# A change to a kernel

A Trainium2 kernel in raw Bass. Each change is traced through the code before it is run; then its result is given, and at the end why.

## The inputs

From the reference program:

~~~python
kernel_name = 'mk_audio_tower_d1_tok_audfeat512_r4_853c15'
~~~

The reference program's inputs, by name, type and shape:

~~~text
x: float32 [8, 64, 1000]
L0_tok_W1: float32 [202, 808]
L0_tok_b1: float32 [808]
L0_tok_W2: float32 [808, 128]
L0_tok_b2: float32 [128]
L0_attn_A: float32 [32, 32]
L0_attn_B: float32 [32, 128]
L0_attn_C: float32 [128, 32]
L0_attn_D: float32 [128]
L0_attn_log_dt: float32 [128]
L0_attn_W_out: float32 [128, 128]
L0_attn_b_out: float32 [128]
L0_ffn_Wuz: float32 [256, 128]
L0_ffn_buz: float32 [256]
L0_ffn_Wwz: float32 [256, 256]
L0_ffn_bwz: float32 [256]
L0_ffn_Wur: float32 [256, 128]
L0_ffn_bur: float32 [256]
L0_ffn_Wwr: float32 [256, 256]
L0_ffn_bwr: float32 [256]
L0_ffn_Wu: float32 [256, 128]
L0_ffn_bu: float32 [256]
L0_ffn_Ww: float32 [256, 256]
L0_ffn_bw: float32 [256]
L0_ffn_Wo: float32 [128, 256]
L0_ffn_bo: float32 [128]
~~~

## The kernel

This version passes the check below. Parts that the changes do not touch are left out, as marked.

~~~python
from contextlib import ExitStack
import concourse.bass as bass
from concourse import mybir
ALU = mybir.AluOpType
ACT = mybir.ActivationFunctionType
F32 = mybir.dt.float32
BF16 = mybir.dt.bfloat16
F16 = mybir.dt.float16
U32 = mybir.dt.uint32
AX = mybir.AxisListType.X
HALF_PI = 1.5707963267948966
TINY = 1e-30
TINY_POWER = 1e-34
EPS = 1e-5
NEWTON = 40
WARM = 26
EARLY = 8
XT_PIECE, SKIP_PIECE = 4, 6
SQRT_PIECE, ATAN_PIECE = 4, 2
SCAN_FROM = 5, 4
WEIGHTS_AT = {(5, 4): 0, (5, 5): 1, (5, 6): 2, (6, 0): 3, (6, 1): 4}
WEIGHT_BANKS = (1, 2, 1, 2, 1)
W_SCALE = 2.0 ** 8
H_SCALE = 2.0 ** 14
A_SCALE = 2.0 ** 4
S_SCALE = A_SCALE * H_SCALE
G_SCALE = W_SCALE * H_SCALE
W_CLAMP = 60000.0
OUT_AT, NORM_AT, TRANSPOSE_AT, LOGIT_AT, GATES_AT = 2, 4, 5, 6, 7
RESULT_AT = 8
SEED_AT = 1
GATE_BANKS = 3, 1, 4, 5
BITS_AT, SEEDS_AT, INPUTS_AT = 3, (3, 4), 5
SPECTRA_LATE = 2
W1_ROWS = 96
LAST_ROWS_AT = 2
def audio_tower(nc, x, W1, b1, W2, b2, A, Bm, C, D, log_dt, W_out, b_out,
                Wuz, buz, Wwz, bwz, Wur, bur, Wwr, bwr, Wu, bu, Ww, bw, Wo, bo, dft, out):
    NB, NC, LEN = x.shape
    KP = dft.shape[0]
    PATCH = 2 * KP
    NS = LEN // PATCH
    NF = PATCH // 2 + 1
    T = NC * NS
    NT = T * NB
    HID = W1.shape[1]
    DM = W2.shape[1]
    N = A.shape[0]
    H = Wwz.shape[0]
    KH = H // 128
    CH = 16
    CT = CH * NB
    NCH = T // CH
    MC = -(-HID // 128)
    ML = HID - 128 * (MC - 1)
    NP = 4
    CP = NC // NP
    PT = CP * NS * NB
    HT = PT // 2
    QS = (-(-PT // CT) + 1) // 2, (PT // CT) // 2
    NG = 2 * NP
    GM = QS[0] * CT
    S0 = -(-NS // 2)
    NCOPY = 128 // N
    SF = 2 * CH
    assert CT == 128 and DM == 128 and KH == 2 and CP * NB == 128 and PT % CT == 0 and HT <= 512 and H == 256 and N == 32
    with ExitStack() as ctx:
        def sb(name, shape, dt=F32):
            return ctx.enter_context(nc.sbuf_tensor(name, shape, dt))
        def sem(name):
            return ctx.enter_context(nc.semaphore(name))
# ... lines 72 to 106 left out
        h1 = sb("h1", [128, QS[0], DM])
        h1b = sb("h1b", [128, QS[0], DM])
        stats = sb("stats", [128, QS[0], 6])
        mv = sb("mv", [128, QS[0], 2])
        var_eps = sb("var_eps", [128, QS[0]])
        rstd = sb("rstd", [128, QS[0]])
        xln = sb("xln", [128, QS[0], DM])
        xlnT = sb("xlnT", [128, NT])
        hres = sb("hres", [128, NT])
        Wout_sb = sb("Wout_sb", [128, DM])
        WoutT = sb("WoutT", [128, DM])
        WDT = sb("WDT", [128, DM])
        C_sb = sb("C_sb", [DM, N])
        WCT = sb("WCT", [128, DM])
        Dcol = sb("Dcol", [DM, 1])
        A_sb = sb("A_sb", [N, N])
        AT = sb("AT", [N, N])
        B_sb = sb("B_sb", [N, DM])
        dtrow = sb("dtrow", [1, DM])
        dtsum = sb("dtsum", [1, 1])
        dtcol = sb("dtcol", [128, 1])
        negdt = sb("negdt", [128, 1])
        Mt = sb("Mt", [N, 2, N])
        sq = sb("sq", [N, N])
        sqsum = sb("sqsum", [N, 1])
        scale0 = sb("scale0", [N, 1])
        eye = sb("eye", [128, N])
        step_w = sb("step_w", [128, 128])
        Xn = sb("Xn", [128, N])
        DY = sb("DY", [128, 128])
        AbarT = sb("AbarT", [128, NCOPY, N])
        eye_s = sb("eye_s", [N, N])
        copies = sb("copies", [128, NCOPY, N])
        a_clamped = sb("a_clamped", [128, 128])
        a_rest = sb("a_rest", [128, 128])
        a_stack = sb("a_stack", [128, 128], F16)
        BbarT = sb("BbarT", [DM, NCOPY, N])
        states = sb("states", [128, CT])
        s_stack = sb("s_stack", [128, NB], F16)
        wnat = sb("wnat", [128, 3, KH, H])
        wunat = sb("wunat", [128, 3, KH, DM])
        wonat = sb("wonat", [DM, H])
        wT = sb("wT", [128, 3, KH * H])
        wres = sb("wres", [128, 3, KH * H])
        w_first = sb("w_first", [128, 3, KH, H], F16)
        w_rest = sb("w_rest", [128, 2, 3, KH, H], BF16)
        WuT = sb("WuT", [128, 3 * KH, 128])
        WoT = sb("WoT", [128, KH, DM])
        h2 = sb("h2", [128, DM])
        stats2 = sb("stats2", [128, 6])
        mv2 = sb("mv2", [128, 2])
        vare2 = sb("vare2", [128, 1])
        rstd2 = sb("rstd2", [128, 1])
        x2 = sb("x2", [128, DM])
        x2T = sb("x2T", [128, CT])
        zeros = sb("zeros", [128, CT])
        SW = KH * NB
        tanh_r = sb("tanh_r", [128, SW])
        tanh_z = sb("tanh_z", [128, SW])
        zgate = sb("zgate", [128, SW])
        coef = sb("coef", [128, SW, 2])
        addend = sb("addend", [128, SW, 2])
        h_hi = sb("h_hi", [128, SW, 2], F16)
        h_lo = sb("h_lo", [128, SW], F16)
        hseq = sb("hseq", [128, CH, SW, 2])
        rh = sb("rh", [128, SW])
        rh_hi = sb("rh_hi", [128, SW], F16)
        rh_lo = sb("rh_lo", [128, SW], F16)
        hchunk = sb("hchunk", [128, KH, CH, NB])
        logit = sb("logit", [128, DM])
        tanh_o = sb("tanh_o", [128, DM])
        res = sb("res", [128, DM])
        ps = ctx.enter_context(nc.psum_tensor("ps", [128, 8, 512], F32))
        def bank(i, p=128, w=512):
            return ps[0:p, i, 0:w]
        def ps_patT(k, g, h):
            return bank(k + (4 if (g, h) == (0, 1) else 0), KP - 1 if k else KP + 1)
        def ps_re(g, h):
            return bank(6 if (g, h) == (0, 1) else 2, NF, HT)
        def ps_im(g, h):
            return bank(7 if (g, h) == (0, 1) else 3, NF, HT)
        ps_hid = [bank(4), bank(5)]
        ps_out, ps_row = bank(6), bank(7)
        ps_rz = [bank(b).rearrange("p (q m t b) -> p q m t b", q=2, m=KH, t=CH) for b in GATE_BANKS[0:2]]
        ps_c = [bank(b, 128, KH * CT).rearrange("p (m t b) -> p m t b", m=KH, t=CH) for b in GATE_BANKS[2:4]]
        def gate_columns(g, c):
            return ps_c[c % 2] if g == 2 else ps_rz[g][:, c % 2]
        ps_s = bank(0, 128, 2 * CT).rearrange("p (q k b) -> p q k b", q=2, k=CH)
        ps_a = bank(1, 128, 128)
        ps_p = bank(2, 128, CT)
        ps_o = bank(7, 128, DM)
        x_in = [sem(f"x_in{g}") for g in range(NP)]
# ... lines 199 to 259 left out
        s_psum = sem("s_psum")
        s_done = sem("s_done")
        a_psum = sem("a_psum")
        ast_done = sem("ast_done")
        shi_done = sem("shi_done")
        slo_done = sem("slo_done")
        p_psum = sem("p_psum")
        h2_done = sem("h2_done")
        st2_done = sem("st2_done")
# ... lines 269 to 274 left out
        x2T_done = sem("x2T_done")
# ... lines 276 to 297 left out
        def tile(t, g):
            return t[:, PT * g:PT * (g + 1)]
        def half_of(t, h):
            return t[:, h * HT:(h + 1) * HT]
        def patches(h):
            s0, s1 = (0, S0) if h == 0 else (S0, NS)
            return s0, s1, slice(128 * s0, 128 * s1)
        def group(n):
            return PT * (n // 2) + (n % 2) * GM, QS[n % 2]
        def msize(m):
            return 128 if m < MC - 1 else ML
        def gate_cols(m):
            return slice(m * NB, (m + 1) * NB)
        HALVES = 2 * NEWTON
        def blocked(n, m, slot):
# ... lines 313 to 335 left out
        def newton_bank(i):
            at = [key[0] for key, j in SLOTS.items() if j == i]
            b = 3 if i < EARLY else 2 if at[0] % 2 else 7
            return bank(b, 128, N), bank(b, 128, 2 * N)
        OUT_T = out.rearrange("b t d -> t b d")
# ... lines 341 to 351 left out
        def patch_columns(tile, h):
            s0, s1, _ = patches(h)
            return tile.rearrange("p (c s b) -> p s b c", s=NS, b=NB)[:, s0:s1]
        def psum_columns(tile, h):
            s0, s1, cols = patches(h)
            return tile[:, 0:cols.stop - cols.start].rearrange("p (s b c) -> p s b c", b=NB, c=CP)
        def even_odd(eng, ops, g):
            xs = x_sb[:, g, :].rearrange("p (s n) -> p s n", s=NS)
            eng.wait_ge(x_in[g], 16 if g else 32)
            ops.tensor_copy(even[:, g, :, 0:KP + 1:KP], xs[:, :, 0:KP + 1:KP])
            ops.tensor_tensor(even[:, g, :, 1:KP], xs[:, :, 1:KP], xs[:, :, 2 * KP - 1:KP:-1], ALU.add)
            return ops.tensor_tensor(odd[:, g], xs[:, :, 1:KP], xs[:, :, 2 * KP - 1:KP:-1],
                                     ALU.subtract).then_inc(parts_done[g], 1)
        def scan(v, dst):
            return v.tensor_tensor_scan(out=dst, data0=coef[:].rearrange("p s i -> p (s i)"),
                                        data1=addend[:].rearrange("p s i -> p (s i)"), initial=0.0,
                                        op0=ALU.mult, op1=ALU.add)
        block = ctx.enter_context(nc.Block())
        @block.sync
        def _(sp):
            def load(g):
                sp.dma_start(x_sb[:, g, :], x[:, CP * g:CP * (g + 1), :]).then_inc(x_in[g], 16)
            sp.dma_start(x_sb[0:64, 0, :], x[0:NB // 2, 0:CP, :]).then_inc(x_in[0], 16)
            sp.dma_start(cos_sb[0:KP], dft[:, 0, 0, :]).then_inc(dft_in, 16)
            sp.dma_start(cos_sb[KP:KP + 1], dft[0:1, 1, 0, :]).then_inc(dft_in, 16)
            sp.dma_start(sin_sb[:], dft[1:KP, 0, 1, :]).then_inc(dft_in, 16)
            load(1)
            sp.dma_start(B_sb[:], Bm).then_inc(ssm_in, 16)
            sp.dma_start(C_sb[:], C).then_inc(ssm_in, 16)
            sp.dma_start(Dcol[:], D.rearrange("(d a) -> d a", a=1)).then_inc(ssm_in, 16)
            sp.dma_start(Wout_sb[:], W_out).then_inc(ssm_in, 16)
            for i, v in enumerate((b2, b_out, bo)):
                sp.dma_start(vec_rows[:, i, :], v.rearrange("(a d) -> a d", a=1)).then_inc(ssm_in, 16)
            for p0, p1 in ((0, W1_ROWS), (W1_ROWS, NF)):
                sp.dma_start(W1_sb[p0:p1], W1.rearrange("(k p) h -> p k h", p=NF)[p0:p1]).then_inc(w1_in, 16)
            sp.dma_start(W2_sb[:, 0:MC - 1, :],
                         W2[0:128 * (MC - 1), :].rearrange("(m p) d -> p m d", p=128)).then_inc(w2_in, 16)
            sp.dma_start(W2_sb[0:ML, MC - 1, :], W2[128 * (MC - 1):HID, :]).then_inc(w2_in, 16)
            for g in range(2, NP):
                load(g)
            for g, (w, u) in enumerate(((Wwr, Wur), (Wwz, Wuz), (Ww, Wu))):
                sp.dma_start(wnat[:, g, :, :], w.rearrange("(m p) k -> p m k", p=128)).then_inc(gru_in, 16)
                sp.dma_start(wunat[:, g, :, :], u.rearrange("(m p) k -> p m k", p=128)).then_inc(gru_in, 16)
            sp.dma_start(wonat[:], Wo).then_inc(gru_in, 16)
            def store(c):
                sp.wait_ge(res_done, c + 1)
                sp.dma_start(OUT_T[bass.ds(c * CH, CH)], res[:]).then_inc(out_dma, 16)
            for c in range(NCH):
                store(c)
            sp.wait_ge(out_dma, 16 * NCH)
        @block.gpsimd
        def _(pool):
            pool.memset(ident[:], 0.0).then_inc(su_pool, 1)
            pool.memset(bias_rows[:], 0.0).then_inc(su_pool, 1)
            pool.wait_ge(su_pool, 2)
            pool.affine_select(out=ident[:], in_=ident[:], compare_op=ALU.not_equal, fill=1.0, base=0,
                               pattern=[[-1, 128]], channel_multiplier=1).then_inc(consts, 1)
            pool.memset(ones_row[:], 1.0).then_inc(consts, 1)
            pool.memset(ones_sq[:], 1.0).then_inc(consts, 1)
            pool.memset(expo_ln[:], -0.5).then_inc(consts, 1)
            for z in (Xn[:], DY[:], step_w[:], AbarT[:].rearrange("p c n -> p (c n)"), states[:]):
                pool.memset(z, 0.0).then_inc(consts, 1)
            pool.memset(coef[:].rearrange("p a n -> p (a n)"), 0.0).then_inc(consts, 1)
            pool.memset(addend[:].rearrange("p a n -> p (a n)"), 0.0).then_inc(consts, 1)
            pool.memset(hseq[:].rearrange("p a b n -> p (a b n)"), 0.0).then_inc(consts, 1)
            pool.memset(h_hi[:].rearrange("p a n -> p (a n)"), 0.0).then_inc(consts, 1)
            pool.memset(h_lo[:], 0.0).then_inc(consts, 1)
            pool.memset(zeros[:], 0.0).then_inc(consts, 1)
            pool.memset(WCT[:], 0.0).then_inc(consts, 1)
            pool.wait_ge(consts, 1)
            pool.tensor_copy(ident_bf[:], ident[:]).then_inc(bf_ident, 1)
            pool.tensor_copy(eye[:], ident[:, 0:N]).then_inc(bf_ident, 1)
            pool.wait_ge(consts, 16)
            pool.tensor_copy(Xn[0:N, :], ident[0:N, 0:N]).then_inc(bf_ident, 1)
            pool.tensor_scalar(step_w[0:N, 0:N], ident[0:N, 0:N], 2.0, None, ALU.mult).then_inc(bf_ident, 1)
            pool.tensor_scalar(eye_s[:], ident[0:N, 0:N], S_SCALE, None, ALU.mult).then_inc(bf_ident, 1)
            for i in range(NCOPY):
                pool.tensor_copy(copies[:, i, :], ident[:, 0:N]).then_inc(bf_ident, 1)
            pool.dma_start(bias_rows[0:MC - 1, :],
                           b1[0:128 * (MC - 1)].rearrange("(m p) -> m p", p=128)).then_inc(rows_in, 16)
            pool.dma_start(bias_rows[MC - 1:MC, 0:ML],
                           b1[128 * (MC - 1):HID].rearrange("(m p) -> m p", m=1)).then_inc(rows_in, 16)
            for i, v in enumerate((bur, buz, bu, bwr, bwz, bw)):
                r = MC + KH * i
                pool.dma_start(bias_rows[r:r + KH, :],
                               v.rearrange("(m p) -> m p", p=128)).then_inc(rows_in, 16)
            def tangent(g):
                for h in range(2):
                    v = half_of(absim[:, g, :], h)
                    pool.wait_ge(rden_done, 2 * g + h + 1)
                    pool.wait_ge(absim_done, 2 * g + h + 1)
                    pool.tensor_tensor(v, v, half_of(rdenom, h), ALU.mult).then_inc(tang_done, 1)
            def fold(g):
                for h in range(2):
                    pool.wait_ge(atan_done, 2 * g + h + 1)
                    pool.tensor_tensor(half_of(neghalf[:, g, :], h), half_of(absim[:, g, :], h),
                                       half_of(neghalf[:, g, :], h), ALU.subtract).then_inc(fold_done, 1)
            def tok_head(n):
# ... lines 450 to 460 left out
            def post(c):
                pool.wait_ge(mv2_done, c + 1)
                pool.sem_inc(pool_passed, 1)
                pool.tensor_scalar(vare2[:], mv2[:, 1:2], EPS, None, ALU.add).then_inc(ve2_done, 1)
                pool.wait_ge(ve2_done, c + 1)
                pool.tensor_tensor(rstd2[:], vare2[:], expo_ln[:, 0:1], ALU.pow).then_inc(rstd2_done, 1)
                pool.tensor_scalar(hres[:, bass.ds(c * DM, DM)], h2[:], 0.5, None, ALU.add).then_inc(h2_stored, 1)
# ... lines 468 to 475 left out
            def body(c, first, last):
                if not first:
                    copy_states(c - 1, 1)
                if not last:
                    post(c + 1)
                if not first:
                    pool.wait_ge(o_psum, c)
                copy_states(c, 0)
# ... lines 484 to 508 left out
        def _(act):
            a = nc.scalar
            act.dma_start(x_sb[64:128, 0, :], x[NB // 2:NB, 0:CP, :]).then_inc(x_in[0], 16)
            act.dma_start(dtrow[:], log_dt.rearrange("(a d) -> a d", a=1)).then_inc(dt_in, 16)
            act.dma_start(A_sb[:], A).then_inc(a_in, 16)
            def copy_patches(g, h):
                act.wait_ge(patT_psum, 2 * g + h + 1)
                if g and h == 0:
                    act.wait_ge(spec_psum, 2 * g)
                a.activation(patch_columns(evenT[:], h), psum_columns(ps_patT(0, g, h), h),
                             ACT.Copy).then_inc(patT0_copied, 1)
            def abs_re(g, h):
                act.wait_ge(spec_psum, 2 * g + h + 1)
                if g and h == 0:
                    act.wait_ge(ang_done, g)
                a.activation(absre[:, h * HT:(h + 1) * HT], ps_re(g, h), ACT.Abs).then_inc(absre_done, 1)
            def square_re(g, h):
                act.wait_ge(absre_done, 2 * g + h + 1)
                a.activation(half_of(re2, h), half_of(absre, h), ACT.Square).then_inc(re2_im2, 1)
            def square_im(g, h):
                act.wait_ge(im_read, 2 * g + h + 1)
                a.activation(half_of(im2, h), half_of(imag[:, g, :], h), ACT.Square).then_inc(re2_im2, 1)
            def abs_im(g, h):
                a.activation(half_of(absim[:, g, :], h), half_of(imag[:, g, :], h), ACT.Abs).then_inc(absim_done, 1)
            def magnitude(g, h):
                act.wait_ge(power_done, 2 * g + h + 1)
                a.activation(half_of(tile(magT, g), h), half_of(power, h), ACT.Sqrt).then_inc(mag_done, 1)
            def arctangent(g, h):
                v = half_of(absim[:, g, :], h)
                act.wait_ge(tang_done, 2 * g + h + 1)
                a.activation(v, v, ACT.Arctan).then_inc(atan_done, 1)
            def load_table(i, f):
                a.activation(spare[:, i:i + 1], ones_row[:, 0:1], f)
            def newton(i):
                ps_nt, ps_nx = newton_bank(i)
                if i % 2 == 0:
                    act.wait_ge(nt_psum, i // 2 + 1)
                    a.activation(DY[0:N, 0:N], ps_nt[0:N, :], ACT.Copy).then_inc(dn_done, 1)
                else:
                    act.wait_ge(nx_psum, i // 2 + 1)
                    a.activation(Xn[N:2 * N, :], ps_nx[N:2 * N, 0:N], ACT.Copy).then_inc(xy_done, 1)
                    a.activation(DY[0:N, N:2 * N], ps_nx[0:N, N:2 * N], ACT.Copy).then_inc(xy_done, 1)
            act.wait_ge(dt_in, 16)
            a.activation(dtrow[:], dtrow[:], ACT.Exp).then_inc(su_act, 1)
            act.wait_ge(consts, 16)
            load_table(0, ACT.Sqrt)
            act.wait_ge(su_pe, 1)
            a.activation(dtcol[:], bank(5)[:, 0:1], ACT.Copy, scale=1.0 / DM).then_inc(su_act, 1)
            for h in range(2):
                copy_patches(0, h)
            for h in range(2):
                abs_re(0, h)
                square_re(0, h)
                square_im(0, h)
                abs_im(0, h)
                if h == 0:
                    magnitude(0, 0)
            newton(0)
            magnitude(0, 1)
            newton(1)
            load_table(1, ACT.Arctan)
            newton(2)
            act.wait_ge(su_pe, 3)
            a.activation(WoutT[:], bank(5)[:, 0:128], ACT.Copy).then_inc(su_act, 1)
            a.activation(b2_bc[:], bank(2)[:, 0:DM], ACT.Copy)
            a.activation(bout_bc[:], bank(2)[:, DM:2 * DM], ACT.Copy).then_inc(su_act, 1)
            a.activation(bo_bc[:], bank(2)[:, 2 * DM:3 * DM], ACT.Copy).then_inc(su_act, 1)
            newton(3)
            arctangent(0, 0)
            copy_patches(1, 0)
            newton(4)
            arctangent(0, 1)
            load_table(2, ACT.Gelu)
            newton(5)
            act.wait_ge(bias_psum, 1)
            a.activation(biasT[:], bank(4)[:, 0:32], ACT.Copy).then_inc(su_act, 1)
            for i in range(6, EARLY):
                newton(i)
            def ssm_tanh(c, k):
                act.wait_ge(s_psum, CH * c + k + 1)
                a.activation(states[:, k * NB:(k + 1) * NB], ps_s[:, c % 2, k, :],
                             ACT.Tanh, scale=1.0 / S_SCALE).then_inc(s_done, 1)
            def ssm_high(c, k):
                act.wait_ge(s_done, CH * c + k + 1)
                a.activation(s_stack[:], states[:, k * NB:(k + 1) * NB], ACT.Copy,
                             scale=H_SCALE).then_inc(shi_done, 1)
            def copy_weights(i):
                act.wait_ge(su_pe, 4 + i)
                if i < 3:
                    a.activation(wT[:, i, :], bank(WEIGHT_BANKS[i]), ACT.Copy,
                                 scale=W_SCALE * (0.5 if i == 2 else 1.0)).then_inc(wT_done, 1)
                elif i == 3:
                    a.activation(WuT[:, 0:4, :].rearrange("p a d -> p (a d)"), bank(WEIGHT_BANKS[3]), ACT.Copy,
                                 scale=G_SCALE).then_inc(wT_done, 1)
                else:
                    b = WEIGHT_BANKS[4]
                    a.activation(WuT[:, 4:6, :].rearrange("p a d -> p (a d)"), ps[:, b, 0:256], ACT.Copy,
                                 scale=G_SCALE)
                    a.activation(WoT[:].rearrange("p a d -> p (a d)"), ps[:, b, 256:512], ACT.Copy,
                                 scale=1.0 / H_SCALE).then_inc(wT_done, 1)
            def copy_xT(n):
                t0, nq = group(n)
                act.wait_ge(xT_psum, n + 1)
                a.activation(xlnT[:, t0:t0 + nq * CT], ps_row[:, 0:nq * CT], ACT.Copy).then_inc(xT_copied, 1)
            def copy_x2T(c):
                act.wait_ge(x2T_psum, c + 1)
                a.activation(x2T[:], ps_p, ACT.Copy).then_inc(x2T_done, 1)
            def seed_gate(c, i):
                g, m = i // KH, i % KH
                a.activation(gate_columns(g, c)[:, m].rearrange("p t b -> p (t b)"), zeros[:],
                             ACT.Identity, bias=gbias[:, i:i + 1]).then_inc(seed_done, 1)
            def serial(n, m, slot):
                if (n, m, slot) in SLOTS:
                    newton(SLOTS[n, m, slot])
                if (n, m, slot) in SCANS:
                    k = SCANS[n, m, slot]
                    ssm_tanh(k // CH, k % CH)
            for n in range(NG):
                nt = group(n)[1] * CT
                g = n // 2 + 1
                for m in range(MC):
                    p = MC * n + m
# ... lines 631 to 647 left out
                    if n % 2 == 0 and g < NP:
                        late = SPECTRA_LATE if n == 0 else 0
                        if m == 1 + late:
                            abs_re(g, 0)
# ... lines 652 to 671 left out
                    if (n, m + 1) == SCAN_FROM:
                        act.wait_ge(c_w_psum, 1)
                        a.activation(WCT[0:N, :], bank(3)[0:N, 0:DM], ACT.Copy).then_inc(wct_done, 1)
            act.wait_ge(bits_set, 4)
            for i in range(2 * KH, 3 * KH):
# ... lines 677 to 679 left out
            def gate(c, j, g):
                return gate_columns(g, c)[:, :, j, :]
            def halves(tile):
                return tile.rearrange("p (m b) -> p m b", m=KH)
            def body(c, out_before, post_next, scan_2, scan_3):
                for j in range(CH):
                    t = CH * c + j
                    act.wait_ge(r_psum, t + 1)
                    a.activation(halves(tanh_r[:]), gate(c, j, 0), ACT.Tanh, scale=0.5 / G_SCALE).then_inc(r_done, 1)
                    act.wait_ge(z_psum, t + 1)
                    a.activation(halves(tanh_z[:]), gate(c, j, 1), ACT.Tanh, scale=0.5 / G_SCALE).then_inc(z_done, 1)
                    if scan_2 and j < CH - 1:
                        ssm_tanh(c + 2, j + 1)
                    if scan_3 and j == CH - 1:
                        ssm_tanh(c + 3, 0)
                    if post_next and 0 <= j - SEED_AT < 2 * KH:
                        seed_gate(c + 1, j - SEED_AT)
                    act.wait_ge(c_psum, t + 1)
                    a.activation(halves(addend[:, :, 0]), gate(c, j, 2), ACT.Tanh, scale=1.0 / G_SCALE).then_inc(c_done, 1)
                    if scan_2 and j < CH - 1 and (c + 2, j + 1) != (NCH - 1, CH - 1):
                        ssm_high(c + 2, j + 1)
                    if scan_3 and j == CH - 1:
                        ssm_high(c + 3, 0)
                    if post_next and 2 * KH <= j - SEED_AT < 3 * KH:
                        seed_gate(c + 1, j - SEED_AT)
                    if not out_before and j == LAST_ROWS_AT + 1:
                        copy_xT(NG - 1)
                    if post_next and j == TRANSPOSE_AT + 1:
                        copy_x2T(c + 1)
                    if out_before and j == LOGIT_AT + 1:
                        act.wait_ge(logit_done, c)
                        a.activation(tanh_o[:], logit[:], ACT.Tanh, scale=0.5).then_inc(tanho_done, 1)
# ... lines 712 to 720 left out
        def _(dve):
            v = nc.vector
            def copy_patches(g, h):
                dve.wait_ge(patT_psum, 2 * g + h + 1)
                if g and h == 0:
                    dve.wait_ge(spec_psum, 2 * g)
                v.tensor_scalar(patch_columns(oddT[:], h), psum_columns(ps_patT(1, g, h), h), 0.0, None,
                                ALU.add).then_inc(patT1_copied, 1)
            def read_spectra(g, h):
                cols = slice(h * HT, (h + 1) * HT)
                dve.wait_ge(spec_psum, 2 * g + h + 1)
                v.tensor_scalar(imag[:, g, cols], ps_im(g, h), 0.0, None, ALU.add).then_inc(im_read, 1)
                dve.wait_ge(absre_done, 2 * g + h + 1)
                v.tensor_scalar(neghalf[:, g, cols], ps_re(g, h), 0.0, HALF_PI, ALU.is_lt,
                                ALU.mult).then_inc(re_read, 1)
            def add_power(g, h):
                dve.wait_ge(re2_im2, 4 * g + 2 * h + 2)
                v.scalar_tensor_tensor(out=half_of(power, h), in0=half_of(re2, h), scalar=TINY_POWER,
                                       in1=half_of(im2, h), op0=ALU.max, op1=ALU.add).then_inc(power_done, 1)
            def denominator(g, h):
                dve.wait_ge(mag_done, 2 * g + h + 1)
                v.scalar_tensor_tensor(out=half_of(denom, h), in0=half_of(absre, h), scalar=TINY,
                                       in1=half_of(tile(magT, g), h), op0=ALU.max,
                                       op1=ALU.add).then_inc(den_done, 1)
            def invert(g, h):
                dve.wait_ge(den_done, 2 * g + h + 1)
                v.reciprocal(half_of(rdenom, h), half_of(denom, h)).then_inc(rden_done, 1)
            def sign(g):
                dve.wait_ge(absim_done, 2 * g + 2)
                v.tensor_scalar(imag[:, g, :].bitcast(U32), imag[:, g, :].bitcast(U32), 0x80000000, None,
                                ALU.bitwise_and).then_inc(sign_done, 1)
# ... lines 752 to 778 left out
            v.tensor_tensor(sq[:], Mt[:, 0, :], Mt[:, 0, :], ALU.mult).then_inc(su_dve, 1)
            v.tensor_scalar(step_w[N:2 * N, 0:N], Mt[:, 0, :], -1.0, None, ALU.mult).then_inc(su_dve, 1)
            dve.wait_ge(su_dve, 8)
            v.reduce_sum(sqsum[:], sq[:], AX).then_inc(su_dve, 1)
# ... lines 783 to 785 left out
            dve.wait_ge(su_dve, 10)
            v.tensor_scalar(Xn[N:2 * N, :], Mt[:, 0, :], scale0[:, 0:1], None, ALU.mult)
            v.tensor_scalar(DY[0:N, N:2 * N], Mt[:, 1, :], scale0[:, 0:1], None, ALU.mult).then_inc(su_dve, 1)
            add_power(0, 0)
            read_spectra(0, 1)
# ... lines 791 to 808 left out
            def residual(n):
                t0, nq = group(n)
                dve.wait_ge(y0_psum, n + 1)
                dve.wait_ge(h1b_done, n + 1)
                v.tensor_tensor(hres[:, t0:t0 + nq * DM], ps_row[:, 0:nq * DM],
                                h1b[:, 0:nq, :].rearrange("p q d -> p (q d)"), ALU.add).then_inc(y0_read, 1)
# ... lines 815 to 833 left out
            def norm(n):
                dve.wait_ge(rstd_done, n + 1)
                for q in range(group(n)[1]):
                    last = v.tensor_scalar(xln[:, q, :], h1[:, q, :], mv[:, q, 0:1], rstd[:, q:q + 1],
                                           ALU.subtract, ALU.mult)
                last.then_inc(xln_done, 1)
            def post_h2(c, first):
                dve.wait_ge(p_psum, c + 1)
                if not first:
                    dve.wait_ge(h2_stored, c)
                v.tensor_tensor(h2[:], ps_p, hres[:, bass.ds(c * DM, DM)], ALU.add).then_inc(h2_done, 1)
            def post_stats(c):
                dve.wait_ge(h2_done, c + 1)
                v.bn_stats(stats2[:], h2[:]).then_inc(st2_done, 1)
            def post_aggr(c):
                dve.wait_ge(st2_done, c + 1)
                dve.sem_inc(dve_passed, 1)
                v.bn_aggr(mv2[:], stats2[:]).then_inc(mv2_done, 1)
            def post_norm(c):
                dve.wait_ge(rstd2_done, c + 1)
                v.tensor_scalar(x2[:], h2[:], mv2[:, 0:1], rstd2[:, 0:1], ALU.subtract,
                                ALU.mult).then_inc(x2_done, 1)
            def discretize():
                dve.wait_ge(xy_done, 2 * NEWTON)
                dve.wait_ge(bf_ident, 5 + NCOPY)
                for i in range(NCOPY):
                    v.scalar_tensor_tensor(out=AbarT[0:N, i, :], in0=DY[0:N, N:2 * N], scalar=2.0 * S_SCALE,
                                           in1=eye_s[:], op0=ALU.mult, op1=ALU.subtract).then_inc(bar_done, 1)
                dve.wait_ge(b_psum, 1)
                for i in range(NCOPY):
                    v.tensor_scalar(BbarT[:, i, :], bank(0)[:, 0:N], dtcol[:, 0:1], S_SCALE, ALU.mult,
                                    ALU.mult).then_inc(bar_done, 1)
            def stack_transition():
                dve.wait_ge(a_psum, 1)
                v.tensor_scalar(a_clamped[:], ps_a, W_CLAMP * H_SCALE, -W_CLAMP * H_SCALE, ALU.min,
                                ALU.max).then_inc(ast_done, 1)
                dve.wait_ge(ast_done, 1)
                v.tensor_scalar(a_stack[:], a_clamped[:], 1.0 / H_SCALE, None, ALU.mult).then_inc(ast_done, 1)
                dve.wait_ge(ast_done, 2)
                v.scalar_tensor_tensor(out=a_rest[:], in0=ps_a, scalar=1.0 / H_SCALE, in1=a_stack[:],
                                       op0=ALU.mult, op1=ALU.subtract).then_inc(ast_done, 1)
                dve.wait_ge(ast_done, 3)
                for b in (1, 3):
                    rows = slice(b * N, (b + 1) * N)
                    v.tensor_scalar(a_stack[rows, :], a_rest[rows, :], W_CLAMP, -W_CLAMP, ALU.min,
                                    ALU.max).then_inc(ast_done, 1)
            def ssm_low(c, k):
                dve.wait_ge(shi_done, CH * c + k + 1 - SF)
                v.scalar_tensor_tensor(out=s_stack[2 * N:128, :], in0=states[2 * N:128, k * NB:(k + 1) * NB],
                                       scalar=H_SCALE, in1=s_stack[2 * N:128, :], op0=ALU.mult,
                                       op1=ALU.subtract).then_inc(slo_done, 1)
            for n in range(NG):
                g = n // 2 + 1
                if n == NG - 1:
                    post_norm(0)
                if n:
                    add_rows(n - 1)
                if n % 2 == 1 and g < NP:
                    invert(g, 1)
                if n:
                    moments(n - 1)
                    norm(n - 1)
                if n == SCAN_FROM[0]:
                    discretize()
                if n % 2 == 0 and g < NP:
                    read_spectra(g, 0)
                    add_power(g, 0)
                    read_spectra(g, 1)
                    add_power(g, 1)
                    denominator(g, 0)
                    denominator(g, 1)
                    invert(g, 0)
                if n % 2 == 1 and g < NP:
                    sign(g)
                    if g + 1 < NP:
                        copy_patches(g + 1, 0)
                    angle(g)
                if n == NG - 2:
                    split_weights(dve, v, 1)
                    split_weights(dve, v, 2)
                if n:
                    residual(n - 1)
                if n == NG - 2:
                    post_h2(0, True)
                    post_stats(0)
                    post_aggr(0)
# ... lines 920 to 924 left out
            def body(c, first, last):
                for j in range(CH):
                    t = CH * c + j
                    h_prev = hseq[:, (j - 1) % CH, :, 1]
                    dve.wait_ge(r_done, t + 1)
                    v.scalar_tensor_tensor(out=rh_hi[:], in0=tanh_r[:], scalar=1.0, in1=h_prev,
                                           op0=ALU.add, op1=ALU.mult).then_inc(rh_hi_done, 1)
                    v.scalar_tensor_tensor(out=rh[:], in0=tanh_r[:], scalar=1.0, in1=h_prev,
                                           op0=ALU.add, op1=ALU.mult).then_inc(rh_full, 1)
                    dve.wait_ge(rh_full, t + 1)
                    v.tensor_tensor(rh_lo[:], rh[:], rh_hi[:], ALU.subtract).then_inc(rh_lo_done, 1)
                    dve.wait_ge(z_done, t + 1)
                    v.tensor_scalar(zgate[:], tanh_z[:], 0.5, 0.5, ALU.mult, ALU.add).then_inc(zg_done, 1)
                    v.tensor_scalar(coef[:, :, 1], tanh_z[:], -0.5 * H_SCALE, 0.5 * H_SCALE, ALU.mult,
                                    ALU.add).then_inc(zh_done, 1)
                    dve.wait_ge(zg_done, t + 1)
                    v.tensor_tensor(addend[:, :, 1], zgate[:], h_prev, ALU.mult).then_inc(zh_done, 1)
                    dve.wait_ge(c_done, t + 1)
                    dve.wait_ge(zh_done, 2 * t + 2)
                    scan(v, h_hi[:].rearrange("p s i -> p (s i)")).then_inc(h_hi_done, 1)
                    if not first and j == 0:
                        dve.wait_ge(hchunk_done, 2 * c - 1)
                    if not first and j == CH // 2:
                        dve.wait_ge(hchunk_done, 2 * c)
                    scan(v, hseq[:, j].rearrange("p s i -> p (s i)")).then_inc(h_full, 1)
                    dve.wait_ge(h_full, t + 1)
                    v.tensor_tensor(h_lo[:], hseq[:, j, :, 1], h_hi[:, :, 1],
                                    ALU.subtract).then_inc(h_lo_done, 1)
                    if c + 2 < NCH and j < CH - 1 and (c + 2, j + 1) != (NCH - 1, CH - 1):
                        ssm_low(c + 2, j + 1)
                    if c + 3 < NCH and j == CH - 1:
                        ssm_low(c + 3, 0)
                    if first and j == 0:
                        moments(NG - 1)
                    if first and j == LAST_ROWS_AT - 1:
                        norm(NG - 1)
                    if first and j == LAST_ROWS_AT + 3:
                        residual(NG - 1)
                    if not last and j == 0:
                        post_h2(c + 1, False)
                    if not last and j == 1:
                        post_stats(c + 1)
                    if not last and j == 2:
                        post_aggr(c + 1)
                    if not last and j == NORM_AT:
                        post_norm(c + 1)
                    if not first and j == LOGIT_AT:
                        dve.wait_ge(o_psum, c)
                        v.tensor_tensor(logit[:], ps_o, bo_bc[:], ALU.add).then_inc(logit_done, 1)
                    if not first and j == RESULT_AT:
                        result(c - 1)
            def result(c):
                dve.wait_ge(tanho_done, c + 1)
                dve.wait_ge(h2_stored, c + 1)
                if c:
                    dve.wait_ge(out_dma, 16 * c)
                v.scalar_tensor_tensor(out=res[:], in0=tanh_o[:], scalar=0.5, in1=hres[:, bass.ds(c * DM, DM)],
                                       op0=ALU.mult, op1=ALU.add).then_inc(res_done, 1)
# ... lines 983 to 990 left out
        def _(pe):
            mm, tr = nc.tensor.matmul, nc.tensor.transpose
            def transposes(g, h):
                s0, s1, cols = patches(h)
# ... lines 995 to 1004 left out
            def spectra(g, h):
# ... lines 1006 to 1013 left out
                for dst, table, part in ((ps_re(g, h), cos_sb, evenT), (ps_im(g, h), sin_sb, oddT)):
                    last = mm(dst, table[:], part[:, h * HT:(h + 1) * HT], start=True, stop=True)
                last.then_inc(spec_psum, 1)
            def wait_newton(i):
                if i % 2:
                    pe.wait_ge(xy_done, i + 1)
                else:
                    pe.wait_ge(dn_done, i // 2 + 1)
            def newton(i):
                ps_nt, ps_nx = newton_bank(i)
                if i:
                    wait_newton(i - 1)
                if i % 2 == 0:
                    mm(ps_nt, step_w[:], Xn[:], start=True, stop=True).then_inc(nt_psum, 1)
                else:
                    mm(ps_nx, DY[:], DY[:, 0:2 * N], start=True, stop=True).then_inc(nx_psum, 1)
            pe.wait_ge(consts, 1)
            for _ in range(WARM):
                tr(bank(6)[:, 0:128], ident[:], ident[:])
            pe.wait_ge(su_dve, 2)
            pe.wait_ge(consts, 16)
            mm(bank(5)[:, 0:1], ones_row[:], dtsum[:], start=True, stop=True).then_inc(su_pe, 1)
            transposes(0, 0)
            pe.wait_ge(su_act, 2)
            transposes(0, 1)
            spectra(0, 0)
            pe.wait_ge(su_dve, 9)
            mm(bank(5)[0:N, 0:1], ones_sq[:], sqsum[:], start=True, stop=True).then_inc(sq_psum, 1)
            spectra(0, 1)
            pe.wait_ge(su_dve, 11)
            pe.wait_ge(bf_ident, 4)
            pe.wait_ge(im_read, 1)
            newton(0)
            pe.wait_ge(ssm_in, 16 * 7)
            pe.wait_ge(re_read, 1)
            mm(bank(2)[:, 0:3 * DM], ones_row[:], vec_rows[:].rearrange("p a d -> p (a d)"),
               start=True, stop=True).then_inc(su_pe, 1)
            newton(1)
            tr(bank(5)[:, 0:128], Wout_sb[:], ident[:]).then_inc(su_pe, 1)
            newton(2)
            transposes(1, 0)
            for i in range(3, 6):
                newton(i)
            pe.wait_ge(rows_in, 16 * 8)
            tr(bank(4)[:, 0:32], bias_rows[:], ident[0:32, 0:32]).then_inc(bias_psum, 1)
            for i in range(6, EARLY):
                newton(i)
            pe.wait_ge(su_act, 6)
            def ssm_input(c):
                mm(ps_s[:, c % 2].rearrange("p k b -> p (k b)"), BbarT[:].rearrange("p c n -> p (c n)"),
                   xlnT[:, c * CT:(c + 1) * CT], start=True, stop=False, skip_group_check=True)
            def ssm_step(c, k, first=False):
                k0 = (k - 1) % CH
                if CH * c + k <= SF:
                    if not first:
                        pe.wait_ge(s_done, CH * c + k)
                    weights, state = AbarT[:].rearrange("p c n -> p (c n)"), states[:, k0 * NB:(k0 + 1) * NB]
                else:
                    pe.wait_ge(slo_done, CH * c + k - SF)
                    weights, state = a_stack[:], s_stack[:]
                mm(ps_s[:, c % 2, k, :], weights, state, start=False, stop=k == CH - 1,
                   skip_group_check=True).then_inc(s_psum, 1)
            def ssm_out(c, first):
                pe.wait_ge(s_done, CH * (c + 1))
                if not first:
                    pe.wait_ge(x2T_done, c)
                mm(ps_p, states[:], WCT[:], start=True, stop=True).then_inc(p_psum, 1)
            def transpose_x2(c):
                pe.wait_ge(x2_done, c + 1)
                tr(ps_p, x2[:], ident[:]).then_inc(x2T_psum, 1)
            def gate_inputs(c, i):
                g, m = i // KH, i % KH
                if i == 0:
                    pe.wait_ge(x2T_done, c + 1)
                pe.wait_ge(seed_done, 3 * KH * c + (g + 1) * KH)
                mm(gate_columns(g, c)[:, m].rearrange("p t b -> p (t b)"), WuT[:, i, :], x2T[:], start=False,
                   stop=True, skip_group_check=True)
            def set_bits(b):
                mm(bank(b), ident_bf[:], w_first[:, 0].rearrange("p k h -> p (k h)"), start=True,
                   stop=True).then_inc(bits_set, 1)
            def transpose_weights(i):
                b = WEIGHT_BANKS[i]
                if i == 0:
                    pe.wait_ge(gru_in, 16 * 7)
                    pe.wait_ge(su_dve, 15)
                    pe.wait_ge(re_read, 2 * NP)
                    pe.wait_ge(im_read, 2 * NP)
                if i >= 2:
                    pe.wait_ge(wT_done, i - 1)
                if i < 3:
                    for k in range(KH):
                        for m in range(KH):
                            last = tr(bank(b)[:, k * H + m * 128:k * H + (m + 1) * 128],
                                      wnat[:, i, m, k * 128:(k + 1) * 128], ident[:])
                elif i == 3:
                    for u in range(4):
                        last = tr(bank(b)[:, u * 128:(u + 1) * 128], wunat[:, u // 2, u % 2, :], ident[:])
                else:
                    for u in range(4, 6):
                        tr(bank(b)[:, (u - 4) * 128:(u - 3) * 128], wunat[:, u // 2, u % 2, :], ident[:])
                    for k in range(KH):
                        last = tr(bank(b)[:, 256 + k * 128:384 + k * 128], wonat[:, k * 128:(k + 1) * 128],
                                  ident[:])
                last.then_inc(su_pe, 1)
            def serial(n, m, slot):
# ... lines 1119 to 1125 left out
                if (n, m, slot) in SCANS:
# ... lines 1127 to 1131 left out
                    if k == CH:
                        pe.wait_ge(wT_done, 5)
                        mm(ps_a, copies[:].rearrange("p c n -> p (c n)"), AbarT[:].rearrange("p c n -> p (c n)"),
                           start=True, stop=True).then_inc(a_psum, 1)
                        ssm_out(0, True)
                        ssm_input(1)
                    ssm_step(k // CH, k % CH, k == 0)
            def up(n, m, half):
                t0, nq = group(n)
                p = MC * n + m
                k = msize(m)
                feats = (magT, angT)[half]
                last = mm(ps_hid[p % 2][0:k, 0:nq * CT], W1_sb[:, half, m * 128:m * 128 + k],
                          feats[:, t0:t0 + nq * CT], start=half == 0, stop=half == 1)
                if half == 1:
                    last.then_inc(hid_psum, 1)
            def down(n, m):
# ... lines 1149 to 1156 left out
                for q in range(nq):
                    last = mm(ps_out[:, q * DM:(q + 1) * DM], hid[0:k, p % 2, q * 128:(q + 1) * 128],
                              W2_sb[0:k, m, :], start=(m == 0 and q == 0), stop=(m == MC - 1),
                              skip_group_check=True)
# ... lines 1161 to 1169 left out
            def skip(n):
# ... lines 1171 to 1174 left out
                for q in range(nq):
                    last = mm(ps_row[:, q * DM:(q + 1) * DM], xlnT[:, t0 + q * CT:t0 + (q + 1) * CT], WDT[:],
                              start=(q == 0), stop=(q == nq - 1), skip_group_check=True)
                last.then_inc(y0_psum, 1)
            pe.wait_ge(su_dve, 12)
            for n in range(NG):
# ... lines 1181 to 1184 left out
                for m in range(MC):
# ... lines 1186 to 1218 left out
                    if (n, m + 1) in WEIGHTS_AT or (m == MC - 1 and (n + 1, 0) in WEIGHTS_AT):
                        transpose_weights(WEIGHTS_AT[(n, m + 1) if m < MC - 1 else (n + 1, 0)])
                    serial(n, m, 1)
                    if m:
# ... lines 1223 to 1226 left out
                    if (n, m + 1) == SCAN_FROM:
                        pe.wait_ge(xy_done, 2 * NEWTON)
                        mm(bank(0)[:, 0:N], B_sb[:], DY[0:N, N:2 * N], start=True, stop=True).then_inc(b_psum, 1)
                        mm(bank(3)[0:N, 0:DM], C_sb[:], WoutT[:], start=True, stop=True).then_inc(c_w_psum, 1)
            down(NG - 1, MC - 1)
            def gate(c, j, g, m):
                return gate_columns(g, c)[:, m, j, :]
            def recur_hi(c, j, g, state):
                for m in range(KH):
                    for k in range(KH):
                        for w in (w_first[:, g, k], w_rest[:, 0, g, k], w_rest[:, 1, g, k]):
                            mm(gate(c, j, g, m), w[:, m * 128:(m + 1) * 128],
                               state[:, k * NB:(k + 1) * NB], start=False, stop=False, skip_group_check=True)
            def recur_lo(c, j, g, state):
                for m in range(KH):
                    for k in range(KH):
                        last = mm(gate(c, j, g, m), w_first[:, g, k, m * 128:(m + 1) * 128],
                                  state[:, k * NB:(k + 1) * NB], start=False, stop=k == KH - 1,
                                  skip_group_check=True)
                return last
            def output_product(c, k):
                if k == 0:
                    pe.wait_ge(hchunk_done, 2 * c + 2)
                last = mm(ps_o, hchunk[:, k].rearrange("p t b -> p (t b)"), WoT[:, k, :],
                          start=k == 0, stop=k == KH - 1)
                if k == KH - 1:
                    last.then_inc(o_psum, 1)
# ... lines 1254 to 1261 left out
                gate_inputs(0, i)
            def body(c, out_before, post_next, scan_2, scan_3):
                for j in range(CH):
                    t = CH * c + j
                    start_of_all = not out_before and j == 0
                    if not start_of_all:
                        pe.wait_ge(h_hi_done, t)
                    if not start_of_all:
                        recur_hi(c, j, 0, h_hi[:, :, 1])
                    if not start_of_all:
                        pe.wait_ge(h_lo_done, t)
                    recur_lo(c, j, 0, h_lo[:]).then_inc(r_psum, 1)
                    if not start_of_all:
                        recur_hi(c, j, 1, h_hi[:, :, 1])
                    recur_lo(c, j, 1, h_lo[:]).then_inc(z_psum, 1)
                    if scan_2 and j < CH - 1:
                        ssm_step(c + 2, j + 1)
                    if scan_3 and j == CH - 1:
                        ssm_step(c + 3, 0)
                    pe.wait_ge(rh_hi_done, t + 1)
                    if not start_of_all:
                        recur_hi(c, j, 2, rh_hi[:])
                    pe.wait_ge(rh_lo_done, t + 1)
                    recur_lo(c, j, 2, rh_lo[:]).then_inc(c_psum, 1)
                    if not out_before and j == LAST_ROWS_AT:
                        transpose_x(NG - 1)
                    if not out_before and j == LAST_ROWS_AT + 2:
                        skip(NG - 1)
                    if out_before and j in (OUT_AT, OUT_AT + 1):
                        output_product(c - 1, j - OUT_AT)
                    if post_next and j == TRANSPOSE_AT:
                        transpose_x2(c + 1)
                    if post_next and 0 <= j - GATES_AT < 3 * KH:
                        i = j - GATES_AT
                        if i // KH == 1:
                            pe.wait_ge(z_done, t + 1)
                        gate_inputs(c + 1, i)
                    if scan_3 and j == CH - 3:
                        pe.wait_ge(s_done, CH * (c + 2) + j + 2)
                        ssm_input(c + 3)
                    if scan_2 and j == CH - 2:
                        ssm_out(c + 2, False)
            body(0, False, True, True, True)
            for c in range(1, NCH - 3):
                body(c, True, True, True, True)
            body(NCH - 3, True, True, True, False)
            body(NCH - 2, True, True, False, False)
            body(NCH - 1, True, False, False, False)
            output_product(NCH - 1, 0)
            output_product(NCH - 1, 1)
_INS = ["x", "L0_tok_W1", "L0_tok_b1", "L0_tok_W2", "L0_tok_b2", "L0_attn_A", "L0_attn_B", "L0_attn_C",
        "L0_attn_D", "L0_attn_log_dt", "L0_attn_W_out", "L0_attn_b_out", "L0_ffn_Wuz", "L0_ffn_buz",
        "L0_ffn_Wwz", "L0_ffn_bwz", "L0_ffn_Wur", "L0_ffn_bur", "L0_ffn_Wwr", "L0_ffn_bwr", "L0_ffn_Wu",
        "L0_ffn_bu", "L0_ffn_Ww", "L0_ffn_bw", "L0_ffn_Wo", "L0_ffn_bo"]
_PATCH = 200
def _dft_table():
    import numpy as np
    n = np.arange(_PATCH)[:, None]
    f = np.arange(_PATCH // 2 + 1)[None, :]
    k = (n * f) % _PATCH
    cos = np.cos(2 * np.pi * k / _PATCH)
    sin = -np.sin(2 * np.pi * k / _PATCH)
    sin[(2 * k) % _PATCH == 0] = 0.0
    both = np.stack([cos, sin], axis=1).reshape(2, _PATCH // 2, 2, _PATCH // 2 + 1)
    return np.ascontiguousarray(both.transpose(1, 0, 2, 3).astype(np.float32))
def kernel(**inputs):
    import numpy as _np
    import concourse.bacc as _bacc
    from concourse import mybir as _mybir
    from concourse.bass_utils import run_bass_kernel_spmd as _run
    nc = _bacc.Bacc("TRN2", target_bir_lowering=False, num_devices=1)
    arrays, args = {}, []
    for name in _INS:
        arrays[f"in_{name}"] = _np.ascontiguousarray(inputs[name])
    arrays["in_dft"] = _dft_table()
    for name, a in arrays.items():
        args.append(nc.dram_tensor(name, a.shape, _mybir.dt.from_np(a.dtype), kind="ExternalInput").ap())
    b, c, n = inputs["x"].shape
    shape = (b, c * (n // _PATCH), inputs["L0_tok_W2"].shape[1])
    args.append(nc.dram_tensor("out_0", shape, _mybir.dt.float32, kind="ExternalOutput").ap())
# ... lines 1342 to 1345 left out
~~~

## The check

Each version is built for the chip and then run in the instruction-level simulator with its race detector on. The run must end, and the outputs must be finite and agree with the reference within bounds. A version can fail by a data race, a semaphore race, a deadlock, NaN or inf, wrong values, a read of memory that it has not written, or a refusal by the build. The simulator fills memory that was never written with NaN and refuses most reads of bytes that still belong to an earlier tile.

## Change 1, to the kernel above

~~~diff
--- before.py
+++ after.py
@@ -141,7 +141,7 @@
         a_rest = sb("a_rest", [128, 128])
         a_stack = sb("a_stack", [128, 128], F16)
         BbarT = sb("BbarT", [DM, NCOPY, N])
-        states = sb("states", [128, CT])
+        states = sb("states", [128, 2, CT])
         s_stack = sb("s_stack", [128, NB], F16)
         wnat = sb("wnat", [128, 3, KH, H])
         wunat = sb("wunat", [128, 3, KH, DM])
@@ -409,7 +409,8 @@
             pool.memset(ones_row[:], 1.0).then_inc(consts, 1)
             pool.memset(ones_sq[:], 1.0).then_inc(consts, 1)
             pool.memset(expo_ln[:], -0.5).then_inc(consts, 1)
-            for z in (Xn[:], DY[:], step_w[:], AbarT[:].rearrange("p c n -> p (c n)"), states[:]):
+            for z in (Xn[:], DY[:], step_w[:], AbarT[:].rearrange("p c n -> p (c n)"),
+                      states[:].rearrange("p q t -> p (q t)")):
                 pool.memset(z, 0.0).then_inc(consts, 1)
             pool.memset(coef[:].rearrange("p a n -> p (a n)"), 0.0).then_inc(consts, 1)
             pool.memset(addend[:].rearrange("p a n -> p (a n)"), 0.0).then_inc(consts, 1)
@@ -586,11 +587,11 @@
                 newton(i)
             def ssm_tanh(c, k):
                 act.wait_ge(s_psum, CH * c + k + 1)
-                a.activation(states[:, k * NB:(k + 1) * NB], ps_s[:, c % 2, k, :],
+                a.activation(states[:, c % 2, k * NB:(k + 1) * NB], ps_s[:, c % 2, k, :],
                              ACT.Tanh, scale=1.0 / S_SCALE).then_inc(s_done, 1)
             def ssm_high(c, k):
                 act.wait_ge(s_done, CH * c + k + 1)
-                a.activation(s_stack[:], states[:, k * NB:(k + 1) * NB], ACT.Copy,
+                a.activation(s_stack[:], states[:, c % 2, k * NB:(k + 1) * NB], ACT.Copy,
                              scale=H_SCALE).then_inc(shi_done, 1)
             def copy_weights(i):
                 act.wait_ge(su_pe, 4 + i)
@@ -879,7 +880,7 @@
                                     ALU.max).then_inc(ast_done, 1)
             def ssm_low(c, k):
                 dve.wait_ge(shi_done, CH * c + k + 1 - SF)
-                v.scalar_tensor_tensor(out=s_stack[2 * N:128, :], in0=states[2 * N:128, k * NB:(k + 1) * NB],
+                v.scalar_tensor_tensor(out=s_stack[2 * N:128, :], in0=states[2 * N:128, c % 2, k * NB:(k + 1) * NB],
                                        scalar=H_SCALE, in1=s_stack[2 * N:128, :], op0=ALU.mult,
                                        op1=ALU.subtract).then_inc(slo_done, 1)
             for n in range(NG):
@@ -1067,7 +1068,7 @@
                 if CH * c + k <= SF:
                     if not first:
                         pe.wait_ge(s_done, CH * c + k)
-                    weights, state = AbarT[:].rearrange("p c n -> p (c n)"), states[:, k0 * NB:(k0 + 1) * NB]
+                    weights, state = AbarT[:].rearrange("p c n -> p (c n)"), states[:, (c if k else c - 1) % 2, k0 * NB:(k0 + 1) * NB]
                 else:
                     pe.wait_ge(slo_done, CH * c + k - SF)
                     weights, state = a_stack[:], s_stack[:]
@@ -1077,7 +1078,7 @@
                 pe.wait_ge(s_done, CH * (c + 1))
                 if not first:
                     pe.wait_ge(x2T_done, c)
-                mm(ps_p, states[:], WCT[:], start=True, stop=True).then_inc(p_psum, 1)
+                mm(ps_p, states[:, c % 2], WCT[:], start=True, stop=True).then_inc(p_psum, 1)
             def transpose_x2(c):
                 pe.wait_ge(x2_done, c + 1)
                 tr(ps_p, x2[:], ident[:]).then_inc(x2T_psum, 1)
@@ -1296,10 +1297,10 @@
                         if i // KH == 1:
                             pe.wait_ge(z_done, t + 1)
                         gate_inputs(c + 1, i)
-                    if scan_3 and j == CH - 3:
-                        pe.wait_ge(s_done, CH * (c + 2) + j + 2)
+                    if scan_3 and j == CH - 2:
+                        pe.wait_ge(s_done, CH * (c + 3))
                         ssm_input(c + 3)
-                    if scan_2 and j == CH - 2:
+                    if scan_2 and j == CH - 1:
                         ssm_out(c + 2, False)
             body(0, False, True, True, True)
             for c in range(1, NCH - 3):
~~~

### Trace

1. Hunks in order.
- `states` becomes `[128, 2, CT]`, with CT = 128: 1024 bytes per partition instead of 512.
- The pool memset covers it through `"p q t -> p (q t)"`, still one increment of `consts`.
- `ssm_tanh` writes `states[:, c % 2, ...]`, and `ssm_high` reads the same half into `s_stack`.
- `ssm_low` reads `states[2 * N:128, c % 2, ...]`.
- `ssm_step` reads half `(c if k else c - 1) % 2`, slot `k0`.
- `ssm_out` reads `states[:, c % 2]` into `ps_p` (bank 2).
- In the PE body, `ssm_input(c + 3)` (bank 0) moves from j = 13 to j = 14 and waits for `s_done` CH*(c+3). `ssm_out(c + 2)` moves from j = 14 to j = 15.

2. Shapes. NB = CT/CH = 8. An integer index drops the middle dimension, so the tanh output is [128, 8], as is `ps_s[:, c % 2, k, :]`. The stationary operand of `ssm_out` is [128, 128] with unit step. `ssm_low` reads [64, 8], and both its SBUF inputs start at partition 64, so one quadrant. The memset list still has five entries, so the `consts` total of 16 stands: 4 before the list, 5 in it, 7 after it. Growth is 512 bytes; the total cannot be formed from the printed lines.

3. Is every first read of `states` backed by a write? Step (0,0) has k0 = 15 and half (0-1) % 2 = 1. If it reads that slot, the memset filled it with zeros, and PE has passed `pe.wait_ge(consts, 16)`. Step (0,1) reads half 0 slot 0, written by tanh(0,0), behind `s_done` >= 1. Step (1,0) reads half 0 slot 15, tanh(0,15), behind `s_done` >= 16. Step (1,1) reads half 1 slot 0. Step (2,0) has CH*c + k = 32 <= SF, so it still takes the `AbarT` branch and reads half 1 slot 15, tanh(1,15), behind 32. Step (2,1) takes `s_stack`. Each parity matches its writer.

4. Do `ssm_high` and `ssm_low` read the half their tanh wrote? All three index c % 2 with the same c. `ssm_high` waits for `s_done` CH*c+k+1; `ssm_low` waits for `shi_done` CH*c+k+1-32, from the Copy that follows that tanh. Both see the right value.

5. Is `s_done` reachable at the new place of `ssm_input`? Body 0, j = 14: PE issues `ssm_step(2, 15)`, then the candidate matmuls, then waits for `s_done` >= 48. ACT at j = 14 waits for `r_psum` and `z_psum` 15, both issued before the step, then runs `ssm_tanh(2, 15)`, which waits for `s_psum` 48, the step just issued. Its increment makes `s_done` 48. Nothing ACT needs before it lies behind the PE wait. The candidate at j = 14 needs `rh_lo_done`, which depends on `r_done` and not on the new wait. No cycle there; in body c the numbers shift by 16c.

6. Bank 0: can `ssm_input(3)` collide with ACT reading bank 0, or spoil an open sum? `ps_s` holds both halves in 256 columns of one bank. The wait for 48 means all tanh reads through (2,15) are finished; the next one, tanh(3,0), needs `s_psum` 49 from the later `ssm_step(3, 0)` at j = 15. So no overlap in time. The Trainium skill's PSUM page says a starting matmul clears the written bits of the whole bank. At j = 14 every step of chunk 2, the 15th included, has been issued and its result read. The clear therefore hits no sum still wanted, and `ssm_input(3)` sets the bits of its own 128 columns, onto which steps (3,0) to (3,15) add.

7. The old place at j = 13 came before `ssm_step(c + 2, 15)`, so by that page the last step's columns had their bits cleared before the step. The new order removes that situation; it cannot add an error of this kind.

8. Is `ssm_input(3)` in front of `ssm_step(3, 0)`? PE reaches j = 14 before j = 15, and the skill's TensorE page says matmuls start and complete in program order. Yes. `xlnT` is read one trip later than before, so its producers had longer.

9. `ssm_out(2)` now comes after `ssm_step(3, 0)`. Could tanh(3,0), possibly running at the same time, overwrite what `ssm_out(2)` reads? tanh(3,0) writes half 1; `ssm_out(2)` reads half 0. With one buffer this would race at slot 0; the halves separate them. Next, tanh(4,0) writes half 0 at j = 15 of body 1. It waits for `s_psum` 65, from `ssm_step(4, 0)`, a PE matmul a whole body later than `ssm_out(2)`. In-order completion orders the read before the write.

10. The same question for the DVE and ACT readers: `ssm_low(2, k)` reads half 0, and tanh(4,k) overwrites it after step (4,k). The step waited for `slo_done` CH*4+k-32, which covers all lows up to (3,k-1), hence (2,k). For chunk 0, tanh(2,k) overwrites half 0 only after step (2,k), which follows `ssm_out(0, True)` on PE. Ordered.

11. Waits in `ssm_out(c + 2)`: `s_done` >= CH*(c+3), already met at j = 14 where scan_3 holds; `x2T_done` >= c+2, supplied by `copy_x2T(c + 1)` at ACT j = 6 of the same body. That copy also ends the last read of `ps_p` from before, and `post_h2(c + 1)` precedes `x2` and its transpose. Bank 2 is free.

12. Consumer of the later `p_psum`: DVE `post_h2(c + 2)` at j = 0 of body c+1 waits for c+3. PE issues `ssm_out(c + 2)` at the end of body c, before its first wait of body c+1, and its own conditions do not need DVE's body c+1. No cycle.

13. Last trips. Body NCH-3 has scan_2 and not scan_3: step (NCH-1,15) at j = 14, no `ssm_input`, `ssm_out(NCH-1)` at j = 15 waiting for 16*NCH, reached by tanh(NCH-1,15). Bodies NCH-2 and NCH-1 run neither. The early calls of `ssm_out` and `ssm_high` partly lie in lines left out, but they go through the changed functions.

14. Weighing. No fault follows from the printed lines. The riskiest new access is `ssm_out(c + 2)` reading `states` beside tanh(c+3,0); `states[:, c % 2, k * NB:(k + 1) * NB]` places that write in the other half, and the PE order before step (c+4,0) closes the reuse. The forecast is a pass.

Verdict before the run: it passes the check (chance of passing: 91 in 100).

### Result

The version passed the check.

## Why change 1 passed

A near version failed with a data race:

~~~text
RaceCondition: Single-core race (core 0)
READ(states) without proper synchronization with prior op WRITE(states) which is Activation instruction #386, but this READ is only synchronized with Activation instructions through #384.
Prior Instruction I-1300 : ACT Activation wait:S[s_psum]>=49 out=[dt.float32@states_set:[[128, 128], [1, 8]]] in=[dt.float32@ps_set+128:[[4096, 128], [1, 8]], 0, 0.000003814697265625, 0] func=ActivationFunctionType.Tanh  update:S[s_done]++1
[cut]
~~~

From that version to this one (the hunks that bear on the fault; 3 others are left out):

~~~diff
--- before.py
+++ after.py
@@ -142,5 +142,5 @@
         a_stack = sb("a_stack", [128, 128], F16)
         BbarT = sb("BbarT", [DM, NCOPY, N])
-        states = sb("states", [128, CT])
+        states = sb("states", [128, 2, CT])
         s_stack = sb("s_stack", [128, NB], F16)
         wnat = sb("wnat", [128, 3, KH, H])
@@ -587,9 +588,9 @@
             def ssm_tanh(c, k):
                 act.wait_ge(s_psum, CH * c + k + 1)
-                a.activation(states[:, k * NB:(k + 1) * NB], ps_s[:, c % 2, k, :],
+                a.activation(states[:, c % 2, k * NB:(k + 1) * NB], ps_s[:, c % 2, k, :],
                              ACT.Tanh, scale=1.0 / S_SCALE).then_inc(s_done, 1)
             def ssm_high(c, k):
                 act.wait_ge(s_done, CH * c + k + 1)
-                a.activation(s_stack[:], states[:, k * NB:(k + 1) * NB], ACT.Copy,
+                a.activation(s_stack[:], states[:, c % 2, k * NB:(k + 1) * NB], ACT.Copy,
                              scale=H_SCALE).then_inc(shi_done, 1)
             def copy_weights(i):
@@ -1078,5 +1079,5 @@
                 if not first:
                     pe.wait_ge(x2T_done, c)
-                mm(ps_p, states[:], WCT[:], start=True, stop=True).then_inc(p_psum, 1)
+                mm(ps_p, states[:, c % 2], WCT[:], start=True, stop=True).then_inc(p_psum, 1)
             def transpose_x2(c):
                 pe.wait_ge(x2_done, c + 1)
~~~

The tightest place is `ssm_out(c + 2, False)`, now at `j == CH - 1`, behind `ssm_step(c + 3, 0)`. That step releases `ssm_tanh(c + 3, 0)` on ACT, and no PE wait stands between the step and `ssm_out` that covers this tanh: `s_done` CH * (c + 3) counts only up to tanh(c+2, 15). The write is kept apart from the read by `states[:, c % 2, k * NB:(k + 1) * NB]` against `mm(ps_p, states[:, c % 2], WCT[:], ...)`: opposite halves.

The near version has one `states[:]`. Its message names the write: `s_psum>=49` is 16 * 3 + 0 + 1, and `ps_set+128` is half 1, so tanh(3, 0), into slot 0. The cut message does not print the reader; likely it is `ssm_out(2)`, which read all of `states`. "Only synchronized with Activation instructions through #384" fits PE having gone through `rh_hi_done`/`rh_lo_done`, which follow `r_done` but not the scan tanh; that #384 is the `tanh_r` activation is likely, not printed.

Reuse of a half by tanh(c+4, 0) is ordered: it waits for `ssm_step(c + 4, 0)`, and the Trainium skill's TensorE page says matmuls complete in program order. The deciding rule, that nothing may write what is being read unordered, comes from the message; the addresses come from the code.

The trace in hindsight. Step 9 decided it: it named tanh(3,0) against `ssm_out(2)` and predicted that "With one buffer this would race at slot 0", which the near version's run confirms. Step 10 is false in one count: "covers all lows up to (3,k-1)". `slo_done` starts with low (2,0), so CH * 4 + k - 32 = 32 + k lows reach (4,k-1), or (3,15) for k = 0. Low (2,k) is still covered, so its conclusion stands. Step 13 leaned partly on left-out early calls. The pass settles for the simulator the doubts on the moved waits (steps 5, 11, 12). Step 7's remark on the old place, that bits were cleared before the last step, is neither confirmed nor refuted by this result; its effect on a chip is not run.

To carry over. When a read of a shared buffer is moved behind the instruction that releases its next writer, check whether that writer still waits for the read or whether the buffer's halves separate them, and then what orders the reuse of the same half.
